# A change to a kernel

A Trainium2 kernel in raw Bass. Each change is traced through the code before it is run; then its result is given, and at the end why.

## The inputs

From the reference program:

~~~python
kernel_name = 'mk_xattn_seq_d4_seqx_r2_4c1af9'
~~~

The reference program's inputs, by name, type and shape:

~~~text
x: float32 [8, 512, 512]
ctx_2048: float32 [8, 512, 1024]
mask_S_fk1: float32 [512]
mask_S_fk0: float32 [512]
L0_xattn_Wq: float32 [512, 1024]
L0_xattn_Wk: float32 [1024, 1024]
L0_xattn_Wv: float32 [1024, 1024]
L0_xattn_Wo: float32 [1024, 512]
L0_xattn_bo: float32 [512]
L0_xattn_token_indices_A: int32 [2]
L0_xattn_token_indices_B: int32 [2]
L1_xattn_wq: float32 [512, 512]
L1_xattn_wk: float32 [1024, 128]
L1_xattn_wv: float32 [1024, 128]
L1_xattn_wo: float32 [512, 512]
L1_xattn_norm_w: float32 [512]
L2_xattn_wq: float32 [512, 512]
L2_xattn_wk: float32 [1024, 128]
L2_xattn_wv: float32 [1024, 128]
L2_xattn_wo: float32 [512, 512]
L2_xattn_norm_w: float32 [512]
L3_xattn_wq: float32 [512, 512]
L3_xattn_wk: float32 [1024, 128]
L3_xattn_wv: float32 [1024, 128]
L3_xattn_wo: float32 [512, 512]
L3_xattn_norm_w: float32 [512]
~~~

## The kernel

This version passes the check below. Parts that the changes do not touch are left out, as marked.

~~~python
from contextlib import ExitStack
import concourse.bass as bass
from concourse import mybir
P = 128
W = 512
F32 = mybir.dt.float32
F32R = mybir.dt.float32r
I32 = mybir.dt.int32
ALU = mybir.AluOpType
ACT = mybir.ActivationFunctionType
AX = mybir.AxisListType
B = 8
C = 512
CT = 1024
S = 512
INNER0 = 1024
INNER = 512
KV = 128
LAYERS = 3
PROJ = INNER0 + LAYERS * KV
KT = S // P
QT = S // P
CK = C // P
EPS = 1e-5
SUPPRESS = 20.0
DMA = 16
SHIFT = 96
BIAS = 64
def as_f32(ap):
    return ap.bitcast(F32)
def project_context(nc, name, ctx_t, weights, scratch, is_k):
    KC = CT // P
    VP = 3
    WB = PROJ // P if is_k else KT * VP
    NCH = KC // 2
    CHUNK_AT = {2 * j + 1: j for j in range(NCH)}
    with ExitStack() as mem:
        def sb(n, shape, dt):
            return mem.enter_context(nc.sbuf_tensor(f"{name}_{n}", shape, dt))
        def sem(n):
            return mem.enter_context(nc.semaphore(f"{name}_{n}"))
# ... lines 42 to 47 left out
        ps = mem.enter_context(nc.psum_tensor(f"{name}_ps", [P, 2, W], F32))
# ... lines 49 to 54 left out
        stored = [sem(f"stored{i}") for i in range(2)]
        w_rows = weights.rearrange("(k p) n -> p k n", p=P)
        taken = out_lo if is_k else out_hi
        def chunk_view(j):
            return raw[:, j % 2, 0:2 * S].rearrange("p (k s) -> p k s", k=2)
        def width(n):
            return W if is_k or n % VP < 2 else LAYERS * KV
        def raw_count(b, j):
            return b * (DMA * NCH // 2) + DMA * (KC // 2 + j // 2 + 1)
        block = mem.enter_context(nc.Block())
        @block.gpsimd
        def _(pool):
            for credit in (taken, *stored):
                pool.sem_inc(credit, 1)
        @block.sync
        def _(sp):
            def load(b, place, j):
                sp.wait_ge(lo_done, place * NCH + KC + j - 1)
                src = ctx_t[b].rearrange("(k p) s -> p k s", p=P)
                sp.dma_start(chunk_view(j), src[:, 2 * j:2 * j + 2, :]).then_inc(raw_in[j % 2], DMA)
            for k in range(KC):
                if k >= 2:
                    sp.wait_ge(lo_done, k - 1)
                sp.dma_start(raw[:, k % 2, :], w_rows[:, k, :]).then_inc(raw_in[k % 2], DMA)
            for j in range(NCH):
                load(0, 0, j)
            with sp.Fori(0, B // 2) as bb:
                for par in range(2):
                    b = bb * 2 + par
                    for n in range(WB):
                        m = par * WB + n
                        sp.wait_ge(taken, 1 + b * WB + n + 1)
                        if is_k:
                            dst = scratch[b, n].rearrange("c p s -> p c s")
                        else:
                            dst = scratch[b, n // VP][:, (n % VP) * W:(n % VP) * W + width(n)]\
                                .rearrange("p (c s) -> p c s", c=1)
                        src = out[m % 2][:, :, 0:width(n)]
                        sp.dma_start(dst, as_f32(src) if is_k else src).then_inc(stored[m % 2], DMA)
                        if n in CHUNK_AT:
                            load((b + 1) % B, b + 1, CHUNK_AT[n])
            for i in range(2):
                sp.wait_ge(stored[i], 1 + DMA * WB * B // 2)
        @block.scalar
        def _(act):
            def round_chunk(place, par, j):
                act.wait_ge(raw_in[j % 2], raw_count(place, j))
                act.activation(c_hi[par][:, 2 * j:2 * j + 2, :], chunk_view(j), ACT.Copy).then_inc(hi_done, 1)
            for k in range(KC):
                act.wait_ge(raw_in[k % 2], DMA * (k // 2 + 1))
                act.activation(w_hi[:, k, :], raw[:, k % 2, :], ACT.Copy).then_inc(hi_done, 1)
            for j in range(NCH):
                round_chunk(0, 0, j)
            with act.Fori(0, B // 2) as bb:
                for par in range(2):
                    b = bb * 2 + par
                    for n in range(WB):
                        m = par * WB + n
                        w = width(n)
                        act.wait_ge(block_done, b * WB + n + 1)
                        act.wait_ge(stored[m % 2], 1 + bb * (DMA * WB) + DMA * (m // 2))
                        act.activation(out[m % 2][:, 0, 0:w], ps[:, m % 2, 0:w], ACT.Copy).then_inc(out_hi, 1)
                        if n in CHUNK_AT:
                            round_chunk(b + 1, 1 - par, CHUNK_AT[n])
        @block.vector
        def _(dve):
            def rest_chunk(place, par, j):
                dve.wait_ge(hi_done, place * NCH + KC + j + 1)
                dve.tensor_tensor(c_lo[par][:, 2 * j:2 * j + 2, :], chunk_view(j),
                                  as_f32(c_hi[par][:, 2 * j:2 * j + 2, :]), ALU.subtract).then_inc(lo_done, 1)
            for k in range(KC):
                dve.wait_ge(hi_done, k + 1)
                dve.tensor_tensor(w_lo[:, k, :], raw[:, k % 2, :], as_f32(w_hi[:, k, :]), ALU.subtract)\
                    .then_inc(lo_done, 1)
            for j in range(NCH):
                rest_chunk(0, 0, j)
            with dve.Fori(0, B // 2) as bb:
                for par in range(2):
                    b = bb * 2 + par
                    for n in range(WB):
                        m = par * WB + n
                        if is_k:
                            dve.wait_ge(out_hi, b * WB + n + 1)
                            dve.tensor_tensor(out[m % 2][:, 1, :], ps[:, m % 2, :], as_f32(out[m % 2][:, 0, :]),
                                              ALU.subtract).then_inc(out_lo, 1)
                        if n in CHUNK_AT:
                            rest_chunk(b + 1, 1 - par, CHUNK_AT[n])
        @block.tensor
        def _(pe):
            with pe.Fori(0, B // 2) as bb:
                for par in range(2):
                    b = bb * 2 + par
                    pe.wait_ge(lo_done, (b + 1) * NCH + KC)
                    for n in range(WB):
                        m = par * WB + n
                        if par == 0 and n < 2:
                            pe.wait_ge(taken, 1 + b * WB)
                        else:
                            pe.wait_ge(taken, 1 + b * WB + n - 1)
                        for k in range(KC):
                            if is_k:
                                pairs = [(w, c[par][:, k, :]) for w, c in ((w_hi, c_hi), (w_hi, c_lo), (w_lo, c_hi))]
                                pairs = [(w[:, k, n * P:(n + 1) * P], c) for w, c in pairs]
                            else:
                                t, c0 = n // VP, (n % VP) * W
                                pairs = [(c[par][:, k, t * P:(t + 1) * P], w[:, k, c0:c0 + width(n)])
                                         for c, w in ((c_hi, w_hi), (c_hi, w_lo), (c_lo, w_hi))]
                            for i, (stationary, moving) in enumerate(pairs):
                                last = pe.matmul(ps[:, m % 2, 0:width(n)], stationary, moving,
                                                 start=(k == 0 and i == 0), stop=(k == KC - 1 and i == 2))
                        last.then_inc(block_done, 1)
class Kind:
    def __init__(self, layers, inner, head, shared_kv):
        self.layers = layers
        self.d = head
        self.T = inner // P
        self.H = P // head
        self.shared = shared_kv
        self.PASS = 4 * head // P
        self.NS = self.H // 2 * KT
        self.M = self.H * QT
        self.KHEADS = 1 if shared_kv else self.H
        assert self.M == 2 * self.NS and self.T % RING == 0
RING = 4
AHEAD = 3
def attention_layers(nc, name, kind, x_in, x_out, k_scratch, v_scratch, wq, wo, norm_w=None, bias=None):
    L, d, T, H, NS, M, PASS = kind.layers, kind.d, kind.T, kind.H, kind.NS, kind.M, kind.PASS
    N = L * B
    has_norm = norm_w is not None
    scale = d ** -0.5
    UT = T // RING
    PV = 2 * KT
    SPLIT_AT = T - AHEAD
    RS = 4 if kind.shared else 1
    XT = CK if has_norm else CK // 2
    XC = CK // XT
    with ExitStack() as mem:
        def sb(n, shape, dt):
            return mem.enter_context(nc.sbuf_tensor(f"{name}_{n}", shape, dt))
        def sem(n):
            return mem.enter_context(nc.semaphore(f"{name}_{n}"))
        wq_hi = sb("wq_hi", [P, CK, T * P], F32R)
        wq_lo = sb("wq_lo", [P, CK, T * P], F32R)
# ... lines 198 to 202 left out
        x_res = sb("x_res", [P, RS, S], F32) if has_norm else x_raw[:, 1:2, :]
# ... lines 204 to 206 left out
        a_lo = sb("a_lo", [P, T, S], F32R)
        q_ops = sb("q_ops", [P, RING, H, PASS, S], F32R)
        k_ops = sb("k_ops", [P, RING, kind.KHEADS, PASS, S], F32R)
        v = sb("v", [P, KT, P], F32)
        probs = sb("probs", [P, NS, 2, S], F32)
        stage = sb("stage", [P, 2, S], F32)
        max_cols = sb("max_cols", [P, P + QT], F32)
        ident = sb("ident", [P, P], F32)
        ones = sb("ones", [P, P if has_norm else d], F32)
        if has_norm:
            w_raw = sb("w_raw", [P, 1, 4 * W], F32)
            qf = sb("qf", [P, S], F32)
            inv = sb("inv", [P, S], F32)
            sq = sb("sq", [P, 2, S], F32)
            ms = sb("ms", [P, 2, S], F32)
            nw = sb("nw", [P, CK], F32)
        else:
# ... lines 224 to 228 left out
            key_no, key_no_i = spare[0:1, 6, :], spare[0:1, 7, :].bitcast(I32)
            b_hi, b_lo = brow.bitcast(F32R), stage[0:2, 0, :].bitcast(F32R)
            ind = [stage[0:1, 1, :].bitcast(F32R), hit[:, 3, :].bitcast(F32R)]
            tok_i = v[0:1, 0, 0:4].bitcast(I32)
            tok, tok_w = v[0:1, 0, 4:8], v[0:1, 0, 8:12]
        ps = mem.enter_context(nc.psum_tensor(f"{name}_ps", [P, 8, W], F32))
        MAXB, OUTB, DENB = (4, 5), 6, 7
        TURNB, QB, SUMB = 4, 5, 5
        OB = (4, 5, 4, 5)
        consts = sem("consts")
        consts_v = sem("consts_v")
        rows_in = sem("rows_in")
        brow_step = sem("brow_step")
        bias_rows = sem("bias_rows")
        rows_set = sem("rows_set")
        w_in = [sem(f"w_in{i}") for i in range(2)]
        nw_in = sem("nw_in")
        w_rounded = sem("w_rounded")
        w_split = sem("w_split")
        x_in_s = sem("x_in")
        x_hi_done = sem("x_hi_done")
        x_split = sem("x_split")
        sq_step = sem("sq_step")
        ssum_done = sem("ssum_done")
        ms_step = sem("ms_step")
# ... lines 254 to 258 left out
        q_in = [sem(f"q_in{i}") for i in range(RING)]
        k_in = [sem(f"k_in{i}") for i in range(RING)]
        v_in = sem("v_in")
        smax = sem("smax")
        reduced = sem("reduced")
# ... lines 264 to 266 left out
        exped = sem("exped")
        pv = sem("pv")
        recip_done = sem("recip_done")
        normed = sem("normed")
        o_hi = sem("o_hi")
        o_lo = sem("o_lo")
        o_proj = sem("o_proj")
        res_in = [sem(f"res_in{i}") for i in range(RS)]
        added = sem("added")
        stored = [sem(f"stored{i}") for i in range(2)]
        def bank(i):
            return ps[:, i, :]
        def k_head(h):
            return 0 if kind.shared else h
        def rows(p):
            return SHIFT if p == PASS - 1 else P
        def place(it, t):
            return (it + 1, t - T) if t >= T else (it, t)
        def ring_count(it, t):
            return it * UT + t // RING + 1
        WCH = 2 * T * P * CK // (4 * W)
        HALF = WCH // 2
        def chunk(w, c):
            src = w.rearrange("(k p) n -> p k n", p=P)
            n = src.shape[1] // HALF
            return src[:, (c % HALF) * n:(c % HALF + 1) * n, :]
        def raw_chunk(c, slot):
            n = (CK if c < HALF else T) // HALF
            return w_raw[:, slot, :].rearrange("p (k n) -> p k n", k=n), range((c % HALF) * n, (c % HALF + 1) * n)
# ... lines 296 to 298 left out
        def _(sp):
            def load_k(it, t, n=None):
                s = t % RING
                b, l = (0, 0) if n is None else (n % B, n // B)
                for i, part in enumerate((0, 1, 0)):
                    at = (i * d) % P
                    dst = as_f32(k_ops[at:at + d, s, :, (i * d) // P, :])
                    if kind.shared:
                        src = k_scratch[b, INNER0 // P + l, part][t * d:(t + 1) * d, :]
                        src = src.rearrange("(h p) s -> p h s", h=1)
                    else:
                        src = k_scratch[b, t, part].rearrange("(h p) s -> p h s", h=H)
                    sp.dma_start(dst, src).then_inc(k_in[s], DMA)
            def load_q(it, t):
                s = t % RING
                sp.wait_ge(q_lo, it * T + t + 1)
                for h in range(H):
                    for i, part in enumerate((qn_hi, qn_hi, qn_lo)):
                        at = (i * d) % P
                        sp.dma_start(as_f32(q_ops[at:at + d, s, h, (i * d) // P, :]),
                                     as_f32(part[h * d:(h + 1) * d, :])).then_inc(q_in[s], DMA)
            def load_v(t, n=None):
                b, l = (0, 0) if n is None else (n % B, n // B)
                src = v_scratch[b].rearrange("k p n -> p k n")
                if kind.shared:
                    sp.dma_start(v[:, :, :], src[:, :, bass.ds(INNER0 + l * KV, KV)]).then_inc(v_in, DMA)
                else:
                    sp.dma_start(v[:, :, :], src[:, :, t * P:(t + 1) * P]).then_inc(v_in, DMA)
            def load_x(b, c):
                src = x_in[b].rearrange("(k p) s -> p k s", p=P)[:, c * XT:(c + 1) * XT, :]
                sp.dma_start(x_raw[:, :, :], src).then_inc(x_in_s, DMA)
            load_x(0, 0)
            if has_norm:
                sp.dma_start(nw[:, :], norm_w[0]).then_inc(nw_in, DMA)
                sp.dma_start(w_raw[:, 0, :].rearrange("p (k n) -> p k n", k=CK), chunk(wq[0], 0)).then_inc(w_in[0], DMA)
            else:
                sp.dma_start(bo_cols[:, :], bias["bo"]).then_inc(rows_in, DMA)
# ... lines 336 to 351 left out
                for c in range(WCH):
                    if c >= 2:
                        sp.wait_ge(w_split, c - 1)
                    if 2 <= c <= XC:
                        sp.wait_ge(x_split, c - 1)
                        load_x(0, c - 1)
                    dst, ks = raw_chunk(c, c % 2)
                    sp.dma_start(dst, chunk((wq if c < HALF else wo)[0], c)).then_inc(w_in[c % 2], DMA)
            for t in range(AHEAD):
                load_k(0, t)
# ... lines 362 to 364 left out
            with sp.Fori(0, N) as it:
                nxt = (it + 1) % N
                for t in range(T):
                    sp.wait_ge(scored, 1 + (it * T + t) * NS)
                    it_q, t_q = place(it, t + AHEAD)
                    load_k(it_q, t_q, it if t + AHEAD < T else nxt)
                    if t == 0:
                        sp.wait_ge(x_split, (it + 1) * XC)
                        for i in range(2):
                            sp.wait_ge(stored[i], 1 + it * (2 * DMA))
                        load_x(nxt % B, 0)
                        if has_norm:
                            with sp.If(it % B == 0):
                                dst = w_raw[:, 0, :].rearrange("p (k n) -> p k n", k=T)
                                sp.wait_ge(w_split, 2 * (it // B) + 1)
                                sp.dma_start(dst, chunk(wo[it // B], 1)).then_inc(w_in[0], DMA)
                    if t == SPLIT_AT:
                        for c in range(1, XC):
                            sp.wait_ge(x_split, (it + 1) * XC + c)
                            load_x(nxt % B, c)
                    if t == SPLIT_AT and has_norm:
                        with sp.If(it % B == B - 1):
                            sp.wait_ge(w_split, 2 * (it // B) + 2)
                            sp.dma_start(w_raw[:, 0, :].rearrange("p (k n) -> p k n", k=CK),
                                         chunk(wq[nxt // B], 0)).then_inc(w_in[0], DMA)
                            sp.dma_start(nw[:, :], norm_w[nxt // B]).then_inc(nw_in, DMA)
                    if t == T - 1:
                        src = x_in[it % B]
                        sp.wait_ge(added, 1 + it * CK)
                        if not has_norm:
                            sp.wait_ge(x_split, (it + 2) * XC)
                        for o in range(RS):
                            sp.dma_start(x_res[:, o, :], src[o * P:(o + 1) * P, :]).then_inc(res_in[o], DMA)
                    if not kind.shared:
                        sp.wait_ge(pv, 1 + (it * T + t + 1) * PV)
                        load_v((t + 1) % T, it if t + 1 < T else nxt)
                    load_q(it_q, t_q)
                if kind.shared:
                    sp.wait_ge(pv, 1 + (it + 1) * (T * PV))
                    load_v(0, nxt)
                for o in range(CK):
                    sp.wait_ge(added, 1 + it * CK + o + 1)
                    sp.dma_start(x_out[it % B][o * P:(o + 1) * P, :], stage[:, o % 2, :]).then_inc(stored[o % 2], DMA)
                    if o + RS < CK:
                        sp.dma_start(x_res[:, (o + RS) % RS, :],
                                     x_in[it % B][(o + RS) * P:(o + RS + 1) * P, :])\
                            .then_inc(res_in[(o + RS) % RS], DMA)
            for i in range(2):
                sp.wait_ge(stored[i], 1 + N * CK // 2 * DMA)
            sp.wait_ge(x_in_s, (N + 1) * XC * DMA)
        @block.gpsimd
        def _(pool):
            for credit in (scored, pv, added, normed, *stored):
                pool.sem_inc(credit, 1)
            pool.memset(ident[:, :], 0.0).then_inc(consts, 1)
            pool.wait_ge(consts, 1)
            pool.affine_select(out=ident[:, :], in_=ident[:, :], compare_op=ALU.not_equal, fill=1.0, base=0,
                               pattern=[[-1, P]], channel_multiplier=1).then_inc(consts, 1)
            if not has_norm:
                pool.iota(key_no_i, pattern=[[1, S]], base=0, channel_multiplier=0).then_inc(consts, 1)
            SQ = 2 * CK - 2
            def split_x(n):
                for c in range(XC):
                    pool.wait_ge(x_hi_done, n * XC + c + 1)
                    for k in range(XT):
                        last = pool.tensor_tensor(x_lo[:, c * XT + k, :], x_raw[:, k, :],
                                                  as_f32(x_hi[:, c * XT + k, :]), ALU.subtract)
                    if not has_norm:
                        last.then_inc(x_split, 1)
                if not has_norm:
                    return
                first = n * SQ
                pool.tensor_tensor(sq[:, 0, :], x_raw[:, 0, :], x_raw[:, 0, :], ALU.mult).then_inc(sq_step, 1)
                for k in range(1, CK):
                    pool.tensor_tensor(sq[:, 1, :], x_raw[:, k, :], x_raw[:, k, :], ALU.mult).then_inc(sq_step, 1)
                    pool.wait_ge(sq_step, first + 2 * k)
                    ins = pool.tensor_tensor(sq[:, 0, :], sq[:, 0, :], sq[:, 1, :], ALU.add)
                    ins.then_inc(x_split if k == CK - 1 else sq_step, 1)
                    if k < CK - 1:
                        pool.wait_ge(sq_step, first + 2 * k + 1)
            def rest_q(it, t):
                if has_norm:
                    pool.wait_ge(q_hi, it * T + t + 1)
                    pool.tensor_tensor(qn_lo[:, :], qf[:, :], as_f32(qn_hi[:, :]), ALU.subtract).then_inc(q_lo, 1)
            def rest_output(it, t):
                pool.wait_ge(o_hi, it * T + t + 1)
                pool.tensor_tensor(a_lo[:, t, :], stage[:, t % 2, :], as_f32(a_hi[:, t, :]), ALU.subtract)\
                    .then_inc(o_lo, 1)
            split_x(0)
            for t in range(AHEAD):
                rest_q(0, t)
            with pool.Fori(0, N) as it:
                for t in range(T):
                    if t > 0:
                        rest_output(it, t - 1)
                    if t == SPLIT_AT:
                        split_x(it + 1)
                    if t == T - 1:
                        rest_output(it, t)
                    rest_q(*place(it, t + AHEAD))
        @block.scalar
        def _(act):
            def round_chunk(c, slot, count, l=0):
                act.wait_ge(w_in[slot], count * DMA)
                raw, ks = raw_chunk(c, slot)
                if c < HALF and has_norm:
                    act.wait_ge(nw_in, (l + 1) * DMA)
                for i, k in enumerate(ks):
                    if c < HALF and has_norm:
                        ins = act.activation(wq_hi[:, k, :], raw[:, i, :], ACT.Copy, scale=nw[:, k:k + 1])
                    else:
                        ins = act.activation((wq_hi if c < HALF else wo_hi)[:, k, :], raw[:, i, :], ACT.Copy)
                ins.then_inc(w_rounded, 1)
            def round_x(n, c):
                act.wait_ge(x_in_s, (n * XC + c + 1) * DMA)
                act.activation(x_hi[:, c * XT:(c + 1) * XT, :], x_raw[:, :, :], ACT.Copy).then_inc(x_hi_done, 1)
            def inv_rms(n):
                act.wait_ge(ms_step, 2 * (n + 1))
                act.activation(inv[:, :], ms[:, 1, :], ACT.Sqrt, scale=scale * scale).then_inc(inv_done, 1)
            def round_q(it, t, first=False):
                if has_norm:
                    act.wait_ge(q_taken, it * T + t + 1)
                else:
                    act.wait_ge(q_proj, it * T + t + 1)
                if not first:
                    it_p, t_p = (it, t - 1) if t > 0 else (it - 1, T - 1)
                    act.wait_ge(q_in[t_p % RING], ring_count(it_p, t_p) * (3 * H * DMA))
                if has_norm:
                    act.activation(qn_hi[:, :], qf[:, :], ACT.Copy).then_inc(q_hi, 1)
                else:
                    act.activation(qn_hi[:, :], bank(QB), ACT.Copy, scale=scale).then_inc(q_hi, 1)
            def shift(it, t):
                act.wait_ge(turned, it * T + t + 1)
                for h in range(H):
                    ins = act.activation(q_ops[SHIFT:SHIFT + 1, t % RING, h, PASS - 1, :],
                                         ps[32 * h:32 * h + 1, TURNB, :], ACT.Copy)
                ins.then_inc(shifted, 1)
            def round_output(it, t):
                act.wait_ge(normed, 1 + it * T + t + 1)
                act.activation(a_hi[:, t, :], stage[:, t % 2, :], ACT.Copy).then_inc(o_hi, 1)
            if has_norm:
                round_x(0, 0)
# ... lines 507 to 516 left out
            with act.Fori(0, N) as it:
                for t in range(T):
                    for s in range(NS):
                        act.wait_ge(scored, 1 + (it * T + t) * NS + s + 1)
                        act.activation(probs[:, s], ps[:, 2 * (s % 2):2 * (s % 2) + 2, :], ACT.Exp)\
                            .then_inc(exped, 1)
                        if t == SPLIT_AT and s % 2 == 1 and s // 2 < XC:
                            round_x(it + 1, s // 2)
                        if t > 0 and s == NS // 2:
                            round_output(it, t - 1)
                        if has_norm and t == 0 and s == NS // 2:
                            with act.If(it % B == 0):
                                round_chunk(1, 0, 2 * (it // B) + 2)
                        if has_norm and t == SPLIT_AT and s == NS // 2:
                            with act.If(it % B == B - 1):
                                round_chunk(0, 0, 2 * (it // B) + 3, it // B + 1)
                    shift(*place(it, t + 1))
                    if has_norm and t == SPLIT_AT:
                        inv_rms(it + 1)
                    if t == T - 1:
                        round_output(it, t)
                    round_q(*place(it, t + AHEAD))
        @block.vector
        def _(dve):
            dve.memset(max_cols[:, :], 0.0).then_inc(consts_v, 1)
            dve.memset(ones[:, :], 1.0).then_inc(consts_v, 1)
            dve.memset(as_f32(q_ops[X0:P, :, :, PASS - 1, :]), 0.0).then_inc(consts_v, 1)
            dve.memset(as_f32(k_ops[X0:P, :, :, PASS - 1, :]), 0.0).then_inc(consts_v, 1)
            dve.wait_ge(consts_v, 4)
            dve.memset(as_f32(k_ops[SHIFT:SHIFT + 1, :, :, PASS - 1, :]), 1.0).then_inc(consts_v, 1)
            if not has_norm:
                dve.wait_ge(rows_in, 5 * DMA)
                dve.wait_ge(consts, 3)
                step = [0]
                def then(ins):
                    step[0] += 1
                    ins.then_inc(brow_step, 1)
                    dve.wait_ge(brow_step, step[0])
                then(dve.tensor_scalar(brow, mrow, -1.0, 1.0, ALU.mult, ALU.add))
# ... lines 556 to 570 left out
            def rest_chunk(c, slot, count):
                dve.wait_ge(w_rounded, count)
                raw, ks = raw_chunk(c, slot)
                hi, lo = (wq_hi, wq_lo) if c < HALF else (wo_hi, wo_lo)
                for i, k in enumerate(ks):
                    if c < HALF and has_norm:
                        ins = dve.scalar_tensor_tensor(out=lo[:, k, :], in0=raw[:, i, :], scalar=nw[:, k:k + 1],
                                                       in1=as_f32(hi[:, k, :]), op0=ALU.mult, op1=ALU.subtract)
                    else:
                        ins = dve.tensor_tensor(lo[:, k, :], raw[:, i, :], as_f32(hi[:, k, :]), ALU.subtract)
                ins.then_inc(w_split, 1)
            def mean_square(n):
                dve.wait_ge(ssum_done, n + 1)
                dve.tensor_scalar(ms[:, 0, :], bank(SUMB), 1.0 / C, EPS, ALU.mult, ALU.add).then_inc(ms_step, 1)
                dve.wait_ge(ms_step, 2 * n + 1)
                dve.reciprocal(ms[:, 1, :], ms[:, 0, :]).then_inc(ms_step, 1)
            def take_q(it, t, first=False):
                if has_norm:
                    dve.wait_ge(q_proj, it * T + t + 1)
                    if not first:
                        dve.wait_ge(q_lo, it * T + t)
                    dve.wait_ge(inv_done, it + 1)
                    dve.tensor_tensor(qf[:, :], bank(QB), inv[:, :], ALU.mult).then_inc(q_taken, 1)
                else:
                    dve.wait_ge(q_hi, it * T + t + 1)
                    dve.scalar_tensor_tensor(out=qn_lo[:, :], in0=bank(QB), scalar=scale, in1=as_f32(qn_hi[:, :]),
                                             op0=ALU.mult, op1=ALU.subtract).then_inc(q_lo, 1)
            def reduce_max(it, t, n):
                dve.wait_ge(smax, (it * T + t) * M + n + 1)
                col = n % QT + 32 * (n // QT)
                dve.tensor_reduce(max_cols[:, col:col + 1], bank(MAXB[n % 2]),
                                  AX.X, ALU.max, negate=True).then_inc(reduced, 1)
            if has_norm:
                rest_chunk(0, 0, 1)
# ... lines 605 to 610 left out
            for n in range(M):
                reduce_max(0, 0, n)
            with dve.Fori(0, N) as it:
                for t in range(T):
                    for n in range(M):
                        reduce_max(*place(it, t + 1), n)
                        if has_norm and t == 0 and n == M // 2:
                            with dve.If(it % B == 0):
                                rest_chunk(1, 0, 2 * (it // B) + 2)
                        if has_norm and t == SPLIT_AT and n == M // 2 + 2:
                            with dve.If(it % B == B - 1):
                                rest_chunk(0, 0, 2 * (it // B) + 3)
                    if has_norm and t == SPLIT_AT:
                        mean_square(it + 1)
                    dve.wait_ge(pv, 1 + (it * T + t + 1) * PV)
                    if t < 2:
                        dve.wait_ge(stored[t], 1 + it * (2 * DMA))
                    else:
                        dve.wait_ge(o_lo, it * T + t - 1)
                    dve.reciprocal(stage[:, t % 2, :], bank(DENB)).then_inc(recip_done, 1)
                    dve.wait_ge(recip_done, it * T + t + 1)
                    dve.tensor_tensor(stage[:, t % 2, :], bank(OUTB), stage[:, t % 2, :], ALU.mult).then_inc(normed, 1)
                    take_q(*place(it, t + AHEAD))
                for o in range(CK):
                    dve.wait_ge(o_proj, it * CK + o + 1)
                    dve.wait_ge(res_in[o % RS], (it * (CK // RS) + o // RS + 1) * DMA)
                    if o >= 2:
                        dve.wait_ge(stored[o % 2], 1 + it * (2 * DMA) + DMA)
                    if has_norm:
                        ins = dve.tensor_tensor(stage[:, o % 2, :], bank(OB[o]), x_res[:, o % RS, :], ALU.add)
                    else:
                        ins = dve.scalar_tensor_tensor(out=stage[:, o % 2, :], in0=bank(OB[o]),
                                                       scalar=bo_cols[:, o:o + 1], in1=x_res[:, o % RS, :],
                                                       op0=ALU.add, op1=ALU.add)
                    ins.then_inc(added, 1)
        @block.tensor
        def _(pe):
            bank_q = q_taken if has_norm else q_lo
            def sum_squares(n):
                pe.wait_ge(x_split, n + 1)
                pe.matmul(bank(SUMB), ones[:, :], sq[:, 0, :], start=True, stop=True).then_inc(ssum_done, 1)
            def project_q(it, t, first=False):
                if t == 0 and not has_norm:
                    pe.wait_ge(x_split, (it + 1) * XC)
                if t == 0 and has_norm:
                    pe.wait_ge(ms_step, 2 * it + 1)
                    if not first:
                        pe.wait_ge(w_split, 2 * (it // B) + 1)
                for k in range(CK):
                    for i, (w, x) in enumerate(((wq_hi, x_hi), (wq_hi, x_lo), (wq_lo, x_hi))):
                        last = pe.matmul(bank(QB), w[:, k, t * P:(t + 1) * P], x[:, k, :],
                                         start=(k == 0 and i == 0), stop=(k == CK - 1 and i == 2))
                last.then_inc(q_proj, 1)
            def maxima(it, t, n):
                s = t % RING
                if n == 0:
                    pe.wait_ge(k_in[s], ring_count(it, t) * (3 * DMA))
                    pe.wait_ge(q_in[s], ring_count(it, t) * (3 * H * DMA))
                elif n >= 2:
                    pe.wait_ge(reduced, (it * T + t) * M + n - 1)
                h, q = n // QT, n % QT
                for p in range(PASS):
                    last = pe.matmul(bank(MAXB[n % 2]), q_ops[0:rows(p), s, h, p, q * P:(q + 1) * P],
                                     k_ops[0:rows(p), s, k_head(h), p, :], start=(p == 0), stop=(p == PASS - 1))
                last.then_inc(smax, 1)
            def turn(it, t):
                pe.wait_ge(reduced, (it * T + t + 1) * M)
                for q in range(QT):
                    last = pe.transpose(ps[:, TURNB, q * P:(q + 1) * P], max_cols[:, q:q + P], ident[:, :])
                last.then_inc(turned, 1)
            def scores(it, t, n):
                s, kt, hp = t % RING, n // (H // 2), n % (H // 2)
                if n == 0:
                    pe.wait_ge(shifted, it * T + t + 1)
                if n >= 2:
                    pe.wait_ge(exped, (it * T + t) * NS + n - 1)
                for j in range(2):
                    h = 2 * hp + j
                    for p in range(PASS):
                        last = pe.matmul(bank(2 * (n % 2) + j), k_ops[:, s, k_head(h), p, kt * P:(kt + 1) * P],
                                         q_ops[:, s, h, p, :], start=(p == 0), stop=(p == PASS - 1))
                last.then_inc(scored, 1)
            def outputs(it, t, kt, part):
                if kt == 0 and part == 0:
                    if kind.shared:
                        if t == 0:
                            pe.wait_ge(v_in, (it + 1) * DMA)
                    else:
                        pe.wait_ge(v_in, (it * T + t + 1) * DMA)
                    pe.wait_ge(normed, 1 + it * T + t)
                pe.wait_ge(exped, (it * T + t) * NS + (kt + 1) * (H // 2))
                for h in range(H):
                    rhs = probs[:, kt * (H // 2) + h // 2, h % 2, :]
                    c0 = (t if kind.shared else h) * d
                    lhs = v[:, kt, c0:c0 + d] if part == 0 else ones[:, 0:d]
                    last = pe.matmul(ps[h * d:(h + 1) * d, OUTB if part == 0 else DENB, :], lhs, rhs,
                                     start=(kt == 0), stop=(kt == KT - 1), skip_group_check=True)
                last.then_inc(pv, 1)
            def project_out(o, tiles):
                for t in tiles:
                    for i, (w, a) in enumerate(((wo_hi, a_hi), (wo_hi, a_lo), (wo_lo, a_hi))):
                        last = pe.matmul(bank(OB[o]), w[:, t, o * P:(o + 1) * P], a[:, t, :],
                                         start=(t == 0 and i == 0), stop=(t == T - 1 and i == 2))
                if T - 1 in tiles:
                    last.then_inc(o_proj, 1)
            pe.wait_ge(consts, 2)
            pe.wait_ge(consts_v, 5)
            if has_norm:
                sum_squares(0)
                pe.wait_ge(w_split, 1)
            else:
                pe.wait_ge(w_split, WCH)
                pe.wait_ge(rows_set, 6 * H * RING * DMA)
            for t in range(AHEAD):
# ... lines 725 to 727 left out
            for n in range(M):
                if n == 1:
                    pe.wait_ge(bank_q, AHEAD)
                maxima(0, 0, n)
            turn(0, 0)
            with pe.Fori(0, N) as it:
                for t in range(T):
                    pieces = [(kt, part) for kt in range(KT) for part in range(2)]
                    for n in range(H // 2):
                        scores(it, t, n)
                    for r in range(NS):
                        if t == 0 and r == 0:
                            pe.wait_ge(added, 1 + it * CK)
                        maxima(*place(it, t + 1), 2 * r)
                        if r == 0:
                            pe.wait_ge(bank_q, it * T + t + AHEAD)
                        maxima(*place(it, t + 1), 2 * r + 1)
                        if H // 2 + r < NS:
                            scores(it, t, H // 2 + r)
                        upto = min((r + 1) * (PV // NS) if H == 2 else r, PV - 1)
                        while PV - len(pieces) < upto:
                            outputs(it, t, *pieces.pop(0))
                    turn(*place(it, t + 1))
                    if has_norm and t == SPLIT_AT:
                        sum_squares(it + 1)
                    for piece in pieces:
                        outputs(it, t, *piece)
                    project_q(*place(it, t + AHEAD))
                if has_norm:
                    pe.wait_ge(w_split, 2 * (it // B) + 2)
                pe.wait_ge(o_lo, (it + 1) * T - 1)
                pe.wait_ge(shifted, (it + 1) * T + 1)
                project_out(0, range(T - 1))
                pe.wait_ge(bank_q, (it + 1) * T + AHEAD)
                project_out(1, range(T - 1))
                pe.wait_ge(o_lo, (it + 1) * T)
                project_out(0, [T - 1])
                project_out(1, [T - 1])
                for o in range(2, CK):
                    pe.wait_ge(added, 1 + it * CK + o - 1)
                    project_out(o, range(T))
def build(nc, a, out):
    k_scratch = nc.dram_tensor("k_scratch", (B, PROJ // P, 2, P, S), F32, kind="Internal").ap()
    v_scratch = nc.dram_tensor("v_scratch", (B, KT, P, PROJ), F32, kind="Internal").ap()
    project_context(nc, "kp", a["ctx_t"], a["wk"], k_scratch, True)
    project_context(nc, "vp", a["ctx_t"], a["wv"], v_scratch, False)
    bias = dict(bo=a["bo"], mask_a=a["mask_a"], mask_b=a["mask_b"], tok_a=a["tok_a"], tok_b=a["tok_b"])
    attention_layers(nc, "a0", Kind(1, INNER0, 64, False), a["x_t"], out, k_scratch, v_scratch,
                     a["wq0"], a["wo0"], bias=bias)
    attention_layers(nc, "a1", Kind(LAYERS, INNER, 32, True), out, out, k_scratch, v_scratch,
                     a["wq"], a["wo"], norm_w=a["norm_w"])
def kernel(**inputs):
# ... lines 780 to 801 left out
    aps = {n: nc.dram_tensor(f"in_{n}", x.shape, mybir.dt.from_np(x.dtype), kind="ExternalInput").ap()
           for n, x in arrays.items()}
    out = nc.dram_tensor("out_t", (B, C, S), F32, kind="ExternalOutput").ap()
# ... lines 805 to 808 left out
~~~

## The check

Each version is built for the chip and then run in the instruction-level simulator with its race detector on. The run must end, and the outputs must be finite and agree with the reference within bounds. A version can fail by a data race, a semaphore race, a deadlock, NaN or inf, wrong values, a read of memory that it has not written, or a refusal by the build. The simulator fills memory that was never written with NaN and refuses most reads of bytes that still belong to an earlier tile. The race detector takes semaphore waits and drains, with what follows from them, as order. Queue order serves between TensorE's matmuls and transposes, except in the row-tile case below; on another engine it does not order a compute instruction's write after an earlier compute instruction's read, whatever the distance. It also counts as data races, when nothing orders them, two engines on one PSUM bank and 32-partition quadrant, reads included; two matmuls from different row tiles of one tiling mode into one bank and quadrant; and two Pool instructions in which different Q7 cores both read or both write the same 16 partitions, the cores being counted from each operand's start partition. A wait on an engine's compute instruction covers its earlier compute instructions. Most reads of SBUF or PSUM bytes last written under another tensor's name are refused, padding included.

## Change 1, to the kernel above

~~~diff
--- before.py
+++ after.py
@@ -186,8 +186,11 @@
     PV = 2 * KT
     SPLIT_AT = T - AHEAD
     RS = 4 if kind.shared else 1
+    RES = 4 if kind.shared else 2
+    UR = CK // RES
     XT = CK if has_norm else CK // 2
     XC = CK // XT
+    SQ = 2 * CK - 1
     with ExitStack() as mem:
         def sb(n, shape, dt):
             return mem.enter_context(nc.sbuf_tensor(f"{name}_{n}", shape, dt))
@@ -210,6 +213,7 @@
         v = sb("v", [P, KT, P], F32)
         probs = sb("probs", [P, NS, 2, S], F32)
         stage = sb("stage", [P, 2, S], F32)
+        results = sb("results", [P, RES, S], F32) if has_norm else stage
         max_cols = sb("max_cols", [P, P + QT], F32)
         ident = sb("ident", [P, P], F32)
         ones = sb("ones", [P, P if has_norm else d], F32)
@@ -234,7 +238,7 @@
         ps = mem.enter_context(nc.psum_tensor(f"{name}_ps", [P, 8, W], F32))
         MAXB, OUTB, DENB = (4, 5), 6, 7
         TURNB, QB, SUMB = 4, 5, 5
-        OB = (4, 5, 4, 5)
+        OB = (4, 5, 2, 3)
         consts = sem("consts")
         consts_v = sem("consts_v")
         rows_in = sem("rows_in")
@@ -273,7 +277,7 @@
         o_proj = sem("o_proj")
         res_in = [sem(f"res_in{i}") for i in range(RS)]
         added = sem("added")
-        stored = [sem(f"stored{i}") for i in range(2)]
+        stored = [sem(f"stored{i}") for i in range(RES)]
         def bank(i):
             return ps[:, i, :]
         def k_head(h):
@@ -370,24 +374,23 @@
                     load_k(it_q, t_q, it if t + AHEAD < T else nxt)
                     if t == 0:
                         sp.wait_ge(x_split, (it + 1) * XC)
-                        for i in range(2):
-                            sp.wait_ge(stored[i], 1 + it * (2 * DMA))
+                        for i in range(RES):
+                            sp.wait_ge(stored[i], 1 + it * (UR * DMA))
                         load_x(nxt % B, 0)
                         if has_norm:
                             with sp.If(it % B == 0):
                                 dst = w_raw[:, 0, :].rearrange("p (k n) -> p k n", k=T)
                                 sp.wait_ge(w_split, 2 * (it // B) + 1)
                                 sp.dma_start(dst, chunk(wo[it // B], 1)).then_inc(w_in[0], DMA)
+                            with sp.If(it % B == B - 1):
+                                sp.wait_ge(w_split, 2 * (it // B) + 2)
+                                sp.dma_start(w_raw[:, 0, :].rearrange("p (k n) -> p k n", k=CK),
+                                             chunk(wq[nxt // B], 0)).then_inc(w_in[0], DMA)
+                                sp.dma_start(nw[:, :], norm_w[nxt // B]).then_inc(nw_in, DMA)
                     if t == SPLIT_AT:
                         for c in range(1, XC):
                             sp.wait_ge(x_split, (it + 1) * XC + c)
                             load_x(nxt % B, c)
-                    if t == SPLIT_AT and has_norm:
-                        with sp.If(it % B == B - 1):
-                            sp.wait_ge(w_split, 2 * (it // B) + 2)
-                            sp.dma_start(w_raw[:, 0, :].rearrange("p (k n) -> p k n", k=CK),
-                                         chunk(wq[nxt // B], 0)).then_inc(w_in[0], DMA)
-                            sp.dma_start(nw[:, :], norm_w[nxt // B]).then_inc(nw_in, DMA)
                     if t == T - 1:
                         src = x_in[it % B]
                         sp.wait_ge(added, 1 + it * CK)
@@ -398,20 +401,26 @@
                     if not kind.shared:
                         sp.wait_ge(pv, 1 + (it * T + t + 1) * PV)
                         load_v((t + 1) % T, it if t + 1 < T else nxt)
-                    load_q(it_q, t_q)
+                    if t < T - 1:
+                        load_q(it_q, t_q)
                 if kind.shared:
                     sp.wait_ge(pv, 1 + (it + 1) * (T * PV))
                     load_v(0, nxt)
                 for o in range(CK):
                     sp.wait_ge(added, 1 + it * CK + o + 1)
-                    sp.dma_start(x_out[it % B][o * P:(o + 1) * P, :], stage[:, o % 2, :]).then_inc(stored[o % 2], DMA)
+                    sp.dma_start(x_out[it % B][o * P:(o + 1) * P, :], results[:, o % RES, :])                        .then_inc(stored[o % RES], DMA)
                     if o + RS < CK:
                         sp.dma_start(x_res[:, (o + RS) % RS, :],
                                      x_in[it % B][(o + RS) * P:(o + RS + 1) * P, :])\
                             .then_inc(res_in[(o + RS) % RS], DMA)
-            for i in range(2):
-                sp.wait_ge(stored[i], 1 + N * CK // 2 * DMA)
+                load_q(it + 1, AHEAD - 1)
+            for i in range(RES):
+                sp.wait_ge(stored[i], 1 + N * UR * DMA)
             sp.wait_ge(x_in_s, (N + 1) * XC * DMA)
+            for t in range(AHEAD):
+                sp.wait_ge(k_in[t], ring_count(N, t) * (3 * DMA))
+                sp.wait_ge(q_in[t], ring_count(N, t) * (3 * H * DMA))
+            sp.wait_ge(v_in, (N + 1 if kind.shared else N * T + 1) * DMA)
         @block.gpsimd
         def _(pool):
             for credit in (scored, pv, added, normed, *stored):
@@ -422,24 +431,21 @@
                                pattern=[[-1, P]], channel_multiplier=1).then_inc(consts, 1)
             if not has_norm:
                 pool.iota(key_no_i, pattern=[[1, S]], base=0, channel_multiplier=0).then_inc(consts, 1)
-            SQ = 2 * CK - 2
             def split_x(n):
                 for c in range(XC):
                     pool.wait_ge(x_hi_done, n * XC + c + 1)
                     for k in range(XT):
                         last = pool.tensor_tensor(x_lo[:, c * XT + k, :], x_raw[:, k, :],
                                                   as_f32(x_hi[:, c * XT + k, :]), ALU.subtract)
-                    if not has_norm:
-                        last.then_inc(x_split, 1)
-                if not has_norm:
-                    return
+                    last.then_inc(x_split, 1)
+            def squares(n):
+                pool.wait_ge(x_in_s, (n + 1) * DMA)
                 first = n * SQ
                 pool.tensor_tensor(sq[:, 0, :], x_raw[:, 0, :], x_raw[:, 0, :], ALU.mult).then_inc(sq_step, 1)
                 for k in range(1, CK):
                     pool.tensor_tensor(sq[:, 1, :], x_raw[:, k, :], x_raw[:, k, :], ALU.mult).then_inc(sq_step, 1)
                     pool.wait_ge(sq_step, first + 2 * k)
-                    ins = pool.tensor_tensor(sq[:, 0, :], sq[:, 0, :], sq[:, 1, :], ALU.add)
-                    ins.then_inc(x_split if k == CK - 1 else sq_step, 1)
+                    pool.tensor_tensor(sq[:, 0, :], sq[:, 0, :], sq[:, 1, :], ALU.add).then_inc(sq_step, 1)
                     if k < CK - 1:
                         pool.wait_ge(sq_step, first + 2 * k + 1)
             def rest_q(it, t):
@@ -450,6 +456,8 @@
                 pool.wait_ge(o_hi, it * T + t + 1)
                 pool.tensor_tensor(a_lo[:, t, :], stage[:, t % 2, :], as_f32(a_hi[:, t, :]), ALU.subtract)\
                     .then_inc(o_lo, 1)
+            if has_norm:
+                squares(0)
             split_x(0)
             for t in range(AHEAD):
                 rest_q(0, t)
@@ -462,6 +470,8 @@
                     if t == T - 1:
                         rest_output(it, t)
                     rest_q(*place(it, t + AHEAD))
+                    if has_norm and t == SPLIT_AT - 1:
+                        squares(it + 1)
         @block.scalar
         def _(act):
             def round_chunk(c, slot, count, l=0):
@@ -533,9 +543,9 @@
                     shift(*place(it, t + 1))
                     if has_norm and t == SPLIT_AT:
                         inv_rms(it + 1)
+                    round_q(*place(it, t + AHEAD))
                     if t == T - 1:
                         round_output(it, t)
-                    round_q(*place(it, t + AHEAD))
         @block.vector
         def _(dve):
             dve.memset(max_cols[:, :], 0.0).then_inc(consts_v, 1)
@@ -614,32 +624,32 @@
                 for t in range(T):
                     for n in range(M):
                         reduce_max(*place(it, t + 1), n)
+                        if has_norm and t == SPLIT_AT and n == NS:
+                            mean_square(it + 1)
                         if has_norm and t == 0 and n == M // 2:
                             with dve.If(it % B == 0):
                                 rest_chunk(1, 0, 2 * (it // B) + 2)
                         if has_norm and t == SPLIT_AT and n == M // 2 + 2:
                             with dve.If(it % B == B - 1):
                                 rest_chunk(0, 0, 2 * (it // B) + 3)
-                    if has_norm and t == SPLIT_AT:
-                        mean_square(it + 1)
                     dve.wait_ge(pv, 1 + (it * T + t + 1) * PV)
                     if t < 2:
-                        dve.wait_ge(stored[t], 1 + it * (2 * DMA))
+                        if not has_norm:
+                            dve.wait_ge(stored[t], 1 + it * (2 * DMA))
                     else:
                         dve.wait_ge(o_lo, it * T + t - 1)
                     dve.reciprocal(stage[:, t % 2, :], bank(DENB)).then_inc(recip_done, 1)
+                    take_q(*place(it, t + AHEAD))
                     dve.wait_ge(recip_done, it * T + t + 1)
                     dve.tensor_tensor(stage[:, t % 2, :], bank(OUTB), stage[:, t % 2, :], ALU.mult).then_inc(normed, 1)
-                    take_q(*place(it, t + AHEAD))
                 for o in range(CK):
                     dve.wait_ge(o_proj, it * CK + o + 1)
                     dve.wait_ge(res_in[o % RS], (it * (CK // RS) + o // RS + 1) * DMA)
-                    if o >= 2:
-                        dve.wait_ge(stored[o % 2], 1 + it * (2 * DMA) + DMA)
+                    dve.wait_ge(stored[o % RES], 1 + it * (UR * DMA) + o // RES * DMA)
                     if has_norm:
-                        ins = dve.tensor_tensor(stage[:, o % 2, :], bank(OB[o]), x_res[:, o % RS, :], ALU.add)
+                        ins = dve.tensor_tensor(results[:, o % RES, :], bank(OB[o]), x_res[:, o % RS, :], ALU.add)
                     else:
-                        ins = dve.scalar_tensor_tensor(out=stage[:, o % 2, :], in0=bank(OB[o]),
+                        ins = dve.scalar_tensor_tensor(out=results[:, o % RES, :], in0=bank(OB[o]),
                                                        scalar=bo_cols[:, o:o + 1], in1=x_res[:, o % RS, :],
                                                        op0=ALU.add, op1=ALU.add)
                     ins.then_inc(added, 1)
@@ -647,10 +657,10 @@
         def _(pe):
             bank_q = q_taken if has_norm else q_lo
             def sum_squares(n):
-                pe.wait_ge(x_split, n + 1)
+                pe.wait_ge(sq_step, (n + 1) * SQ)
                 pe.matmul(bank(SUMB), ones[:, :], sq[:, 0, :], start=True, stop=True).then_inc(ssum_done, 1)
             def project_q(it, t, first=False):
-                if t == 0 and not has_norm:
+                if t == 0:
                     pe.wait_ge(x_split, (it + 1) * XC)
                 if t == 0 and has_norm:
                     pe.wait_ge(ms_step, 2 * it + 1)
@@ -734,22 +744,30 @@
                 for t in range(T):
                     pieces = [(kt, part) for kt in range(KT) for part in range(2)]
                     for n in range(H // 2):
+                        if t == 0 and n == 1:
+                            pe.wait_ge(added, 1 + it * CK)
                         scores(it, t, n)
+                    if t == 0 and H == 2:
+                        pe.wait_ge(added, 1 + it * CK)
                     for r in range(NS):
-                        if t == 0 and r == 0:
-                            pe.wait_ge(added, 1 + it * CK)
                         maxima(*place(it, t + 1), 2 * r)
                         if r == 0:
                             pe.wait_ge(bank_q, it * T + t + AHEAD)
-                        maxima(*place(it, t + 1), 2 * r + 1)
+                        summing = has_norm and t == SPLIT_AT and r == NS // 2
+                        if summing:
+                            pe.wait_ge(reduced, (it * T + t + 1) * M + 2 * r)
+                            sum_squares(it + 1)
+                        else:
+                            maxima(*place(it, t + 1), 2 * r + 1)
                         if H // 2 + r < NS:
                             scores(it, t, H // 2 + r)
                         upto = min((r + 1) * (PV // NS) if H == 2 else r, PV - 1)
                         while PV - len(pieces) < upto:
                             outputs(it, t, *pieces.pop(0))
+                        if summing:
+                            pe.wait_ge(ms_step, 2 * it + 3)
+                            maxima(*place(it, t + 1), 2 * r + 1)
                     turn(*place(it, t + 1))
-                    if has_norm and t == SPLIT_AT:
-                        sum_squares(it + 1)
                     for piece in pieces:
                         outputs(it, t, *piece)
                     project_q(*place(it, t + AHEAD))
@@ -763,8 +781,8 @@
                 pe.wait_ge(o_lo, (it + 1) * T)
                 project_out(0, [T - 1])
                 project_out(1, [T - 1])
+                pe.wait_ge(exped, (it + 1) * (T * NS))
                 for o in range(2, CK):
-                    pe.wait_ge(added, 1 + it * CK + o - 1)
                     project_out(o, range(T))
 def build(nc, a, out):
     k_scratch = nc.dram_tensor("k_scratch", (B, PROJ // P, 2, P, S), F32, kind="Internal").ap()
~~~

### Trace

1. Hunks in order.
- New constants `RES`, `UR`, `SQ = 2 * CK - 1`.
- New tile `results` (a1 only; a0 aliases `stage`).
- `OB` becomes banks (4, 5, 2, 3); `stored` has `RES` semaphores.
- SP: `stored` waits rescaled; the `wq`/`nw` load moves from `t == SPLIT_AT` to `t == 0`; the last `load_q` moves behind the stores; tail waits on `k_in`, `q_in`, `v_in`.
- Pool: `squares` is cut out of `split_x`; `x_split` now fires after the subtracts; `squares(it + 1)` at `t == SPLIT_AT - 1`.
- ACT: `round_q` before the last `round_output`.
- DVE: `mean_square` moves into the `n` loop; `stored[t]` wait dropped for a1; `take_q` moves between reciprocal and multiply; adds write `results`.
- PE: `sum_squares` waits on `sq_step` and moves into the `r` loop; `added` waits move; `exped` wait before banks 2, 3.

2. Numbers. a0: T=8, H=2, NS=4, M=8, XC=2, RES=2, UR=2, SPLIT_AT=5, N=8. a1: T=4, H=4, NS=8, M=16, XC=1, RES=4, UR=1, SPLIT_AT=1, N=24, SQ=7. a0 runs first. The prologues (lines 362-364, 507-516, 605-610, 725-727) and several tile declarations are left out.

3. Space in a1. `results` is 4×512×4 = 8 KiB per partition. Printed tiles in KiB: wq 16, x_res 8, a_lo 8, q_ops 32, k_ops 8, v 2, probs 32, stage 4, w_raw 8, qf 2, inv 2, sq 4, ms 4, small tiles about 1.6, results 8: about 140. The total cannot be formed, since the remaining declarations are left out.

4. Does moving `take_q` ahead of the multiply deadlock a0 at t=7? DVE `take_q(it+1, 2)` waits on `q_hi`. ACT's order is now `shift`, `round_q`, `round_output`. `round_q` needs `q_proj` and `q_in` of tile (it+1, 1). PE issues `project_q` after the outputs, with no need for this tile's `normed`. SP issues `load_q(it+1, 1)` at t=6. `round_output` then waits on `normed`, which follows `take_q`. The ACT swap removes the cycle. For t<7, `round_output(t)` sits in trip t+1, after `round_q` of trip t. At t=5, `project_q(it+1, 0)` waits `x_split >= (it+2)*2`; Pool's `split_x` needs ACT's `round_x` at s=1, 3 and SP's `load_x(…, 1)`, which is issued at t=5 ahead of the `pv` wait. No cycle. In a1 `take_q` needs `q_lo` of the previous tile (Pool, trip t−1) and `inv_done`, both independent of `normed(t)`.

5. Banks 2, 3 as output banks. Write: `pe.wait_ge(exped, (it + 1) * (T * NS))` equals the trip's last exp count (32 in both kinds), so ACT has left those banks. The next scores into banks 2, 3 are n=1. For a1 the wait on `added` is at `n == 1` of the first loop; for a0 that loop has only n=0 and the `H == 2` wait precedes `scores(…, 1)`. The value `1 + it*4` covers all four adds and precedes the maxima into banks 4, 5. Scores n=0 use banks 0, 1, which the adds never read.

6. `stored` counts. a0, o=2: `1 + it*32 + 16`, the old value; o=0: `1 + it*32`. At o=0, 1 the `stage` slot was last read by Pool's `rest_output`, ordered through `o_proj`, which follows `pe.wait_ge(o_lo, (it + 1) * T)`. a1: `1 + it*16` per slot; the tail is `1 + 24*16`. The dropped `stored[t]` wait in a1: no DMA reads `stage` now, and the reciprocal at t=0 follows the adds' `o_proj` wait, which covers `o_lo`. Closed.

7. SP tail. `ring_count(N, t)` = N·UT+1 for t<3: a1 25, loads per slot 1 (prologue) + 24. a0: 17, and slots 0-2 get 1 + 2·8. `v_in`: 25 and 65 loads. These are reachable. The moved `load_q(it+1, 2)` needs `q_lo`, which step 4 shows independent of the stores; its first consumer is `maxima(it+1, 2)` in the next trip.

8. Bank 5 in the summing round (a1, t=1, r=4). `reduced >= (it*4+2)*16 + 8` covers reduce n=7, the last reader of bank 5. DVE runs `mean_square` after reduce n=8; PE's maxima n=9 waits `ms_step >= 2*it+3`, the first increment of `mean_square(it+1)`. In between PE issues scores 6 and output pieces, which need only ACT and the earlier `normed`. Bank 5 is ordered.

9. `sq_step`: per call 1 + 3·2 = 7 increments; the waits `first+2k` and `first+2k+1` give 2, 3, 4, 5, 6, and `sum_squares(n)` waits 7(n+1). `squares(it+1)` overwrites `sq` after `rest_q(it, 3)`, which chains through `q_hi`, `q_taken`, `q_proj` to a PE instruction later than `sum_squares(it)`.

10. Does `load_x` overwrite `x_raw` while `squares` reads it? SP waits `x_split >= it+1`; Pool issues `squares(it)` before `split_x(it)`, and a wait on an engine's compute instruction covers its earlier compute instructions. The read of new data waits `x_in_s >= (n+1)*16`. Closed.

11. The moved `wq`/`nw` load. It fires at it=7, 15, 23, t=0, behind `w_split >= 2*(it//B)+2`, which is the `wo` split of trip it=0 of that layer. Readers of `w_raw` and `nw` for the layer are its two `round_chunk`/`rest_chunk` pairs, all covered by that count. The old position had the same wait; `w_in[0]` reaches `(2l+3)*16` only after ACT passed `(2l+2)*16`, by `w_rounded` then `w_split`. ACT overwrites `wq_hi` at t=1, s=4, after `scored` of t=1, later on PE than `project_q(it, 3)`. DVE's `wq_lo` write follows `w_rounded`.

12. `project_q(it+1, 0)` at t=1 in a1 formerly got `x_split` through `sum_squares`; it now waits `x_split >= it+2` itself. In the prologue, `project_q(0, 0, first)` waits `x_split >= 1`. `round_x(it+1)` overwrites `x_hi` at t=1, s=1, after `scored`, later than `project_q(it, 3)`.

13. `ms` and `inv`. `mean_square(it+1)` writes `ms[:, 1]`, last read by ACT's `inv_rms(it)`; DVE waited `inv_done >= it+1` in `take_q`. `inv_rms(it+1)` overwrites `inv`, last read by `take_q(it, 3)` at t=0, which precedes the `ms_step` increments on DVE. Covered.

14. `take_q` reads bank 5 (QB). The next PE write is maxima n=1, behind `bank_q`, or `project_out(1)`, behind `bank_q >= (it+1)*T+3`. `project_q` writes bank 5 after `turn`, which waits for all reduces. In a0 ACT reads QB before DVE by `q_hi`. `qf` is rewritten after `q_lo`, which follows `q_hi`. The reciprocal's read of bank 7 and the multiply's read of bank 6 are still covered by `normed` before the next outputs.

15. `qn_hi`/`qn_lo` with the delayed `load_q(it+1, 2)`: the next `round_q(it+1, 3)` waits `q_in[2]` for that load; `qn_lo` writers follow `q_hi`. The ring slot 2 of `q_ops` was last read by scores of tile (it, 2) or (it, 6), covered by SP's `scored` wait at t=T−1. In-place `x_out` in a1: `load_x(nxt)` reads a batch stored at least seven trips earlier, behind the `stored` waits on all four slots.

16. Forecast. No race, cycle or miscount appears in the printed lines. The riskiest new access is `sum_squares` into bank 5 amid the maxima, closed by the `reduced` wait before it and `pe.wait_ge(ms_step, 2 * it + 3)` after it. SBUF space for `results` remains unsummed. A pass is expected.

Verdict before the run: it passes the check (chance of passing: 77 in 100).

### Result

The version passed the check.

## Why change 1 passed

A near version failed with a data race:

~~~text
RaceCondition: Single-core race (core 0)
WRITE(a1_q_ops) without proper synchronization with prior op READ(a0_qn_hi) that updates a0_q_in2 to 1616, but this WRITE only waited on a0_q_in2 >= 1536. The prior op is SDMA packets on HWDGE queue of SP (qSPDynamicHW) engines 0,1,2,3,4,5,6,7,8,9,10,11,12,13,14,15 (#1077 on engine 0).
Prior Instruction I-3111 :  SP DMACopy out=[dt.float32@a0_q_ops_set+529408:[[8192, 64], [1, 512]]] in=[dt.float32@a0_qn_hi_set+32768:[[512, 64], [1, 512]]] queue=qSPDynamicHW mode=Copy oob_is_err=True cce_op=AluOpType.bypass single_packet=False ant_dge_precooked=False  update:S[a0_q_in2]+=16
[cut]
~~~

From that version to this one:

~~~diff
--- before.py
+++ after.py
@@ -418,4 +418,8 @@
                 sp.wait_ge(stored[i], 1 + N * UR * DMA)
             sp.wait_ge(x_in_s, (N + 1) * XC * DMA)
+            for t in range(AHEAD):
+                sp.wait_ge(k_in[t], ring_count(N, t) * (3 * DMA))
+                sp.wait_ge(q_in[t], ring_count(N, t) * (3 * H * DMA))
+            sp.wait_ge(v_in, (N + 1 if kind.shared else N * T + 1) * DMA)
         @block.gpsimd
         def _(pool):
~~~

The weakest place is the end of `a0`, where `a1` takes over the same SBUF bytes. The change moves `load_q(it + 1, AHEAD - 1)` behind the stores. On the last trip it loads tile (8, 2), which no `maxima` or `round_q` waits for.

One load adds 3·2·16 = 96 to `q_in[2]`. Tile (7, 6) has `ring_count` 16, giving 1536, the last value waited on in the near version. The final load ends at 17·96 = 1632, and 1616 is its fifth DMA, a read of `qn_hi`. The message shows that read unordered against a write of `a1_q_ops`, likely one of `a1`'s first writes there; the writer is cut off.

The closing line is `sp.wait_ge(q_in[t], ring_count(N, t) * (3 * H * DMA))`, which waits for 1632. The rule comes from the Trainium skill, "DMA: Bandwidth & Descriptors": a DMA is complete only when its full semaphore increment has arrived.

In the earlier kernel this load preceded the stores. The final `stored` waits likely covered it, since that page says a semaphore write lands after the same DMA engine's earlier writes. Removing only the `k_in` or `v_in` wait: not run.

On a chip. No chip run of this version is shown, and a pass in the simulator leaves that open.

The trace in hindsight. The trace reached the pass without seeing the risk that the near version's run exposes. Step 7 counted the tail waits correctly (17 and 25 loads) but tested only that they are reachable.

Step 7, "its first consumer is `maxima(it+1, 2)` in the next trip", fails at it = N−1: no trip follows. Step 15, "the next `round_q(it+1, 3)` waits `q_in[2]`", fails there too; only the tail wait, 1632 in `a0`, covers that load. Step 16 therefore missed the last `load_q` when ranking accesses.

Steps 3 and 7 (prologue `load_q` and `load_v` counts) rested on left-out lines. The pass settles the space for `results` and those counts.

To carry over. When a prefetch DMA is moved to the end of a loop body, follow the last trip, where its consumer never runs. Check that the block waits for that DMA's own full semaphore count, or for something that covers it, before a later block reuses its source or destination bytes.
